# A change to a kernel

A Trainium2 kernel in Tile for eight cores. Each change is traced through the code before it is run; then its result is given, and at the end why.

## The inputs

From the reference program:

~~~python
kernel_name = 'mk_flamingo_gated_d1_seqx_r4_b375f2'
~~~

The reference program's inputs, by name, type and shape, before any split over the cores:

~~~text
x: bfloat16 [4, 512, 512]
ctx_1024: bfloat16 [4, 512, 256]
g_xattn: bfloat16 [1]
g_ffn: bfloat16 [1]
L0_xattn_in_proj_w: bfloat16 [512, 256]
L0_xattn_conv_w: bfloat16 [512, 4]
L0_xattn_conv_b: bfloat16 [512]
L0_xattn_x_proj_w: bfloat16 [48, 512]
L0_xattn_dt_proj_w: bfloat16 [512, 16]
L0_xattn_dt_proj_b: bfloat16 [512]
L0_xattn_A_log: bfloat16 [512, 16]
L0_xattn_D: bfloat16 [512]
L0_ffn_W1: bfloat16 [7, 512, 512]
L0_ffn_Wg: bfloat16 [7, 512, 512]
L0_ffn_W2: bfloat16 [7, 512, 512]
L0_ffn_Ws1: bfloat16 [512, 512]
L0_ffn_Wsg: bfloat16 [512, 512]
L0_ffn_Ws2: bfloat16 [512, 512]
L0_ffn_gate_w: bfloat16 [512, 7]
L0_ffn_gate_b: bfloat16 [7]
L0_ffn_biases: bfloat16 [7]
~~~

## The kernel

This version passes the check below. Parts that the changes do not touch are left out, as marked.

~~~python
import concourse.bass as bass
from concourse import mybir
from concourse.masks import make_identity
from concourse.kernels.custom_comms.mesh import tile_mesh_alltoall_device, tile_mesh_allgather_device
BF = mybir.dt.bfloat16
F32 = mybir.dt.float32
U32 = mybir.dt.uint32
I32 = mybir.dt.int32
ACT = mybir.ActivationFunctionType
ALU = mybir.AluOpType
AX = mybir.AxisListType
GROUPS = [list(range(8))]
B, L, DX, DM, NS, DR = 4, 512, 512, 256, 16, 16
NE = 7
CHUNKS = [(0, 256), (256, 256)]
# ... lines 16 to 23 left out
def kernel(tc, ins, outs):
    nc = tc.nc
    out = outs[0]
    V, S, G, T = nc.vector, nc.scalar, nc.gpsimd, nc.tensor
    from contextlib import ExitStack
    with ExitStack() as es:
        const = es.enter_context(tc.sbuf_pool(name="const", bufs=1))
        work = es.enter_context(tc.sbuf_pool(name="work", bufs=2))
        dram = es.enter_context(tc.tile_pool(name="dram", bufs=1, space=bass.MemoryType.DRAM))
        psm = es.enter_context(tc.psum_pool(name="psm", bufs=1))
        ssm_sb = tc.sbuf_pool(name="ssm_sb", bufs=1)
        sp = ssm_sb.__enter__()
        S.preload_act_table_set("exp_and_others")
        order = tc.manual_schedule()
        order.__enter__()
        ctx_sb = sp.tile([128, 4, DM], BF, name="ctx_sb")
        w_sb = sp.tile([128, 2, 2, DM], BF, name="w_sb")
        nc.sync.dma_start(out=w_sb[:], in_=ins["L0_xattn_in_proj_w"][:, :].rearrange("(h p t) d -> p h t d", h=2, t=2))
        S.dma_start(out=ctx_sb[:], in_=ins["ctx_1024"][0].rearrange("(t p) d -> p t d", p=128))
        cw_bf = sp.tile([128, 2, 2, 4], BF, name="cw_bf")
        nc.sync.dma_start(out=cw_bf[:], in_=ins["L0_xattn_conv_w"][:, :].rearrange("(h p t) k -> p h t k", h=2, t=2))
        xp_sb = sp.tile([48, 512], BF, name="xp_sb")
        S.dma_start(out=xp_sb[:], in_=ins["L0_xattn_x_proj_w"][:, :])
        cb_row = sp.tile([128, 512], BF, name="cb_row")
        G.memset(cb_row[:], 0.0)
        nc.sync.dma_start(out=cb_row[0:1, :], in_=ins["L0_xattn_conv_b"][:].unsqueeze(0))
        dtw_sb = sp.tile([128, 2, DR], BF, name="dtw_sb")
        S.dma_start(out=dtw_sb[:], in_=ins["L0_xattn_dt_proj_w"][:, :].rearrange("(p t) r -> p t r", t=2))
        dtwT = sp.tile([DR + 1, 128, 2], BF, name="dtwT")
        nc.sync.dma_start(out=dtwT[DR:DR + 1, :, :].rearrange("o p t -> o (p t)"), in_=ins["L0_xattn_dt_proj_b"][:].unsqueeze(0))
        alog = sp.tile([128, 2, NS], BF, name="alog")
        S.dma_start(out=alog[:], in_=ins["L0_xattn_A_log"][:, :].rearrange("(p t) r -> p t r", t=2))
        bias_bc = const.tile([128, 8], BF, name="bias_bc")
        V.memset(bias_bc[:], -1e30)
        ident = const.tile([128, 128], BF, name="ident")
        make_identity(nc, ident[:])
        pidx_i = const.tile([128, 1], I32, name="pidx_i")
        G.iota(pidx_i[:], pattern=[[0, 1]], base=0, channel_multiplier=1)
        pid = nc.sync.partition_id()
        half_v = nc.vector.partition_id() // 4
        G.dma_start(out=bias_bc[:, 0:NE], in_=ins["L0_ffn_biases"][:].unsqueeze(0).broadcast_to([128, NE]))
        g_bf = const.tile([128, 2], BF, name="g_bf")
        G.dma_start(out=g_bf[:, 0:1], in_=ins["g_xattn"][:].unsqueeze(0).broadcast_to([128, 1]))
        G.dma_start(out=g_bf[:, 1:2], in_=ins["g_ffn"][:].unsqueeze(0).broadcast_to([128, 1]))
        D_bf = sp.tile([128, 2], BF, name="D_bf")
        G.dma_start(out=D_bf[:], in_=ins["L0_xattn_D"][:].rearrange("(p t) -> p t", t=2))
        gb_col = const.tile([NE, 1], BF, name="gb_col")
        G.dma_start(out=gb_col[:], in_=ins["L0_ffn_gate_b"][:].unsqueeze(1))
        gw_sb = sp.tile([128, 4, NE], BF, name="gw_sb")
        G.dma_start(out=gw_sb[:], in_=ins["L0_ffn_gate_w"][:, :].rearrange("(k p) e -> p k e", p=128))
        xflat = ins["x"][:, :, :].rearrange("b l d -> (b l) d")
        z_sb = sp.tile([128, 2, 512], BF, name="z_sb")
        nc.sync.dma_start(out=z_sb[:], in_=xflat[bass.ds((pid % 4) * 512 + (pid // 4) * 256, 256), :].rearrange("(p t) d -> p t d", t=2))
        xt_sb = []
        for c, (l0, Lc) in enumerate(CHUNKS):
            n = Lc // 8
            xt = const.tile([4 * n, 512], BF, name=f"xt{c}")
            for b in range(4):
                nc.sync.dma_start(out=xt[b * n:(b + 1) * n, :], in_=ins["x"][b, bass.ds(l0 + pid * n, n), :])
            xt_sb.append(xt)
        w1s, wgs, w2s = [None] * 8, [None] * 8, [None] * 8
        def load_slot(s, srcs, pool=None, **kw):
            for lst, nm, src in zip((w1s, wgs, w2s), ("w1", "wg", "w2"), srcs):
                t = (pool or const).tile([128, 4, 512], BF, name=f"{nm}_{s}")
                nc.sync.dma_start(out=t[:], in_=src, **kw)
                lst[s] = t
        def load_routed(s, pool=None, **kw):
            e = nc.sync.value_load(bidx[0:1, s:s + 1], min_val=0, max_val=NE - 1)
            load_slot(s, [ins[k][bass.ds(e, 1), :, :].rearrange("o (k p) h -> p (o k) h", p=128) for k in ("L0_ffn_W1", "L0_ffn_Wg", "L0_ffn_W2")], pool, **kw)
        def load_all_weights():
            load_slot(7, [ins[k][:, :].rearrange("(k p) h -> p k h", p=128) for k in ("L0_ffn_Ws1", "L0_ffn_Wsg", "L0_ffn_Ws2")])
            for s in range(3):
                load_routed(s)
        ssm_ps = tc.psum_pool(name="ssm_ps", bufs=1)
        sps = ssm_ps.__enter__()
        def misc(shape, name, dt=F32, bufs=2):
            return psm.tile(shape, dt, name=name, tag="misc", bufs=bufs)
        mhalf = const.tile([128, 1], F32, name="mhalf")
        V.memset(mhalf[:], -0.5)
        halves = sp.tile([128, 256], BF, name="halves")
        G.memset(halves[:], 0.5)
        xpad = sp.tile([128, 4, 3 + 512], BF, name="xpad")
        V.memset(xpad[:, :, 0:3], 0.0)
        pidx = const.tile([128, 1], F32, name="pidx")
        V.tensor_copy(pidx[:], pidx_i[:])
        I4 = sp.tile([128, 128, 4], BF, name="I4")
        V.tensor_copy(I4[:], ident[:].unsqueeze(2).broadcast_to([128, 128, 4]))
        I16 = sp.tile([128, 128, NS], BF, name="I16")
        G.tensor_copy(I16[:], ident[:].unsqueeze(2).broadcast_to([128, 128, NS]))
        dtlo = []
        for c, (l0, Lc) in enumerate(CHUNKS):
            dl = sp.tile([DR + 1, Lc], BF, name=f"dtlo{c}")
            G.memset(dl[:], 1.0)
            dtlo.append(dl)
        warm = sp.tile([128, 128], BF, name="warm")
        V.memset(warm[:], 0.0)
        wps = misc([128, 128], "wps")
        for i in range(20):
            T.matmul(wps[:], warm[:], warm[:], start=True, stop=True)
        V.tensor_scalar(cw_bf[:], cw_bf[:], 0.5, None, op0=ALU.mult)
        diagcw = sp.tile([128, 4, 128, 4], BF, name="diagcw")
        def mk_diag(e):
            V.tensor_tensor(diagcw[:, e], I4[:], cw_bf[:, e // 2, e % 2, :].unsqueeze(1).broadcast_to([128, 128, 4]), op=ALU.mult)
        mk_diag(0)
        WT = sp.tile([128, 2, 4, 128], BF, name="WT")
        ctxT = sp.tile([128, 2, 512], BF, name="ctxT")
        for dk in range(2):
            pt = sps.tile([128, 4, 128], BF, name="ptw", tag="dbu", bufs=2)
            for e in range(4):
                T.transpose(pt[:, e, :], w_sb[:, e // 2, e % 2, dk * 128:(dk + 1) * 128], ident[:])
            (S.copy if dk else V.tensor_copy)(WT[:, dk], pt[:])
        for hl_ in range(2):
            pt = misc([128, 2, 2, 128], "pt", BF)
            for q in range(2):
                lt = hl_ * 2 + q
                for dk in range(2):
# ... lines 140 to 154 stand in the diff
                e = ep * 2 + q
# ... lines 156 to 198 stand in the diff
            for i in range(2):
                cb_t = sp.tile([128, NS // 2, Lc], BF, name=f"cbc{c}_{i}")
# ... lines 201 to 217 stand in the diff
        def dt_mm(c):
# ... lines 219 to 294 stand in the diff
            G.tensor_copy(Dv[:], D_bf[:])
            for t in range(2):
# ... lines 297 to 312 stand in the diff
            for kt in range(4):
                T.transpose(gq[:, kt, :], gw_sb[:, kt, :], ident[:])
            gT = sp.tile([NE, 4, 128], BF, name="gT")
            S.copy(gT[:], gq[:])
            gp = misc([128, 4, NE], "gp")
            for kt in range(4):
# ... lines 319 to 373 stand in the diff
            n = Lc // 8
            tk = 4 * n
            xp_ = misc([tk, 512], "x1p")
            T.matmul(xp_[:], ident[0:tk, 0:tk], xt_sb[c][:], start=True, stop=False, skip_group_check=True)
            rv = work.tile([128, 2, 2, 4, n], BF, name="rv")
            for h in range(2):
                V.tensor_copy(rv[:, h], recv[:, h * 4:(h + 1) * 4].rearrange("p b t l -> p t b l"))
            for kt in range(4):
                T.matmul(xp_[:, bass.ds((kt // 2) * 256 + kt % 2, 128, step=2)], rv[:, kt // 2, kt % 2].rearrange("p b l -> p (b l)"), ident[:], start=False, stop=(kt == 3), skip_group_check=True)
            st = work.tile([tk, 6], F32, name="st2")
            V.bn_stats(st[:], xp_[:])
            x1 = const.tile([tk, 512], F32, name=f"x1{c}")
            S.copy(x1[:], xp_[:])
            mv = work.tile([tk, 2], F32, name="mv2")
            V.bn_aggr(mv[:], st[:])
            ve = work.tile([tk, 1], F32, name="ve")
            V.tensor_scalar(ve[:], mv[:, 1:2], 1e-5, None, op0=ALU.add)
            r = work.tile([tk, 1], F32, name="r")
            G.tensor_tensor(r[:], ve[:], mhalf[0:tk, 0:1], op=ALU.pow)
            xr = work.tile([tk, 512], BF, name="xr")
            V.tensor_scalar(xr[:], xp_[:], mv[:, 0:1], r[:], op0=ALU.subtract, op1=ALU.mult)
            xnp = misc([128, 4, tk], "xnp", BF)
            for kt in range(4):
                T.transpose(xnp[:, kt, :], xr[:, kt * 128:(kt + 1) * 128], ident[0:tk, 0:tk])
            xn = const.tile([128, 4, tk], BF, name=f"xnT{c}")
            S.copy(xn[:], xnp[:])
            lg = misc([tk, NE], "lg")
            for kt in range(4):
                T.matmul(lg[:], xn[:, kt, :], gwp[:, kt, :], start=(kt == 0), stop=False)
            T.matmul(lg[:], gb_col[:].broadcast_to([NE, tk]), sel8[0:NE, 0:NE], start=False, stop=True)
            mx = work.tile([tk, 1], F32, name="mx")
            V.tensor_reduce(mx[:], lg[:], axis=AX.X, op=ALU.max, negate=True)
            pe = work.tile([tk, 8], F32, name="pe")
            G.memset(pe[:], 0.0)
            ps_ = work.tile([tk, 1], F32, name="psx")
            S.activation(pe[:, 0:NE], lg[:], ACT.Exp, bias=mx[:], accum_out=ps_[:])
            rp = work.tile([tk, 1], F32, name="rp")
            V.reciprocal(rp[:], ps_[:])
            bi = work.tile([tk, 8], F32, name="bi")
            V.scalar_tensor_tensor(bi[:], pe[:], rp[:], bsort[0:tk, :], op0=ALU.mult, op1=ALU.add)
            b8 = work.tile([tk, 8], F32, name="b8")
            V.max(b8[:], bi[:])
            wm = work.tile([tk, 8], F32, name="wm")
            ws = work.tile([tk, 1], F32, name="ws")
            V.scalar_tensor_tensor(wm[:], bi[:], b8[:, 2:3], pe[:], op0=ALU.is_ge, op1=ALU.mult, accum_out=ws[:])
            V.reciprocal(ws[:], ws[:])
            wf = work.tile([tk, 8], BF, name="wf")
            V.tensor_scalar(wf[:], wm[:], ws[:], tgh[0:tk, 1:2], op0=ALU.mult, op1=ALU.mult)
            V.tensor_copy(wf[:, 7:8], tgh[0:tk, 1:2])
            wb = const.tile([128, 8, tk], BF, name=f"wbc{c}")
            for q in range(2):
                wbp = misc([128, 4, tk], "wbp")
                for j in range(4):
                    s = q * 4 + j
                    T.matmul(wbp[:, j, :], wf[:, s:s + 1].broadcast_to([tk, 128]), ident[0:tk, 0:tk], start=True, stop=True)
                S.copy(wb[:, q * 4:(q + 1) * 4, :], wbp[:])
            x1s[c], xnT[c], wbc[c] = x1, xn, wb
            outp[c] = pool.tile([tk, 512], F32, name=f"outp{c}", tag=f"outp{c}", bufs=1)
        def expert(c, s, first):
            tk = CHUNKS[c][1] // 2
            xw = work.tile([128, 4, tk], BF, name="xw")
            (V if c == 0 else G).tensor_tensor(xw[:], xnT[c][:], wbc[c][:, s, :].unsqueeze(1).broadcast_to([128, 4, tk]), op=ALU.mult)
            hid = work.tile([128, 4, tk], BF, name="hid")
            for hp in range(2):
                hps = misc([128, 2, 2, tk], "hps")
                for q in range(2):
                    ht = hp * 2 + q
                    for i, (w, xx) in enumerate(((w1s, xnT[c]), (wgs, xw))):
                        for kt in range(4):
                            T.matmul(hps[:, i, q, :], w[s][:, kt, ht * 128:(ht + 1) * 128], xx[:, kt, :], start=(kt == 0), stop=(kt == 3))
                th = work.tile([128, 2, tk], BF, name="eth")
                S.activation(th[:], hps[:, 0], ACT.Tanh, scale=0.5)
                sl = work.tile([128, 2, tk], BF, name="esl")
                V.scalar_tensor_tensor(sl[:], th[:], 1.0, hps[:, 0], op0=ALU.add, op1=ALU.mult)
                V.tensor_tensor(hid[:, hp * 2:hp * 2 + 2, :], sl[:], hps[:, 1], op=ALU.mult)
            for ht in range(4):
                T.matmul(outp[c][:], hid[:, ht, :], w2s[s][:, ht, :], start=(first and ht == 0), stop=False, skip_group_check=True)
        def finish(c, tail):
            l0, Lc = CHUNKS[c]
            n = Lc // 8
            tk = 4 * n
            ob = tail.tile([tk, 512], BF, name=f"ob{c}")
            V.tensor_tensor(ob[:], outp[c][:], x1s[c][:], op=ALU.add)
            ev = tail.tile([tk, 8, 512], BF, name=f"every{c}")
            tile_mesh_allgather_device(tc, ev[:], ob[:], "R p f -> S p R f", replica_groups=GROUPS)
# ... lines 459 to 484 stand in the diff
        ssm_sb.__exit__(None, None, None)
        with tc.psum_pool(name="tail_ps", bufs=1) as tps, tc.sbuf_pool(name="tail_sb", bufs=1) as tail:
# ... lines 487 to 493 stand in the diff
            for s in range(3, NE):
                with tc.If(nact > s):
                    for c in range(2):
                        expert(c, s, False)
            for c in range(2):
                finish(c, tail)
~~~

## The check

Each version is built for the chip and then run in the instruction-level simulator with its race detector on. The run must end, and the outputs must be finite and agree with the reference within bounds. A version can fail by a data race, a semaphore race, a deadlock, NaN or inf, wrong values, a read of memory that it has not written, or a refusal by the build. The simulator fills memory that was never written with NaN and refuses most reads of bytes that still belong to an earlier tile. Tile gives a tile its slot at its first write; tiles of one tag take their slots in the order in which the code first writes them, while other ready work may be reordered; a deadlock over slots is found when the kernel is built.

## Change 1, to the kernel above

~~~diff
--- before.py
+++ after.py
@@ -140,15 +140,19 @@
                     T.transpose(pt[:, dk, q, :], ctx_sb[:, lt, dk * 128:(dk + 1) * 128], ident[:])
             (S.copy if hl_ else V.tensor_copy)(ctxT[:, :, hl_ * 256:hl_ * 256 + 256], pt[:].rearrange("p a b c -> p a (b c)"))
         u = [sp.tile([128, 4, Lc], BF, name=f"u{c}") for c, (l0, Lc) in enumerate(CHUNKS)]
-        def in_proj(c):
-            l0, Lc = CHUNKS[c]
-            for ep in range(2):
-                xp2 = sps.tile([128, 2, Lc], F32, name="xip", tag="dbu", bufs=2)
-                for q in range(2):
-                    for dk in range(2):
-                        T.matmul(xp2[:, q, :], WT[:, dk, ep * 2 + q, :], ctxT[:, dk, l0:l0 + Lc], start=(dk == 0), stop=(dk == 1))
-                (S.copy if ep else V.tensor_copy)(xpad[:, ep * 2:ep * 2 + 2, 3 + l0:3 + l0 + Lc], xp2[:])
-        def conv(c, ep):
+        xips = {}
+        def in_proj_mm(c, ep):
+            l0, Lc = CHUNKS[c]
+            xp2 = sps.tile([128, 2, Lc], F32, name="xip", tag="dbu", bufs=2)
+            for q in range(2):
+                for dk in range(2):
+                    T.matmul(xp2[:, q, :], WT[:, dk, ep * 2 + q, :], ctxT[:, dk, l0:l0 + Lc], start=(dk == 0), stop=(dk == 1))
+            xips[c, ep] = xp2
+        def in_proj_ev(c, ep, cp):
+            l0, Lc = CHUNKS[c]
+            cp(xpad[:, ep * 2:ep * 2 + 2, 3 + l0:3 + l0 + Lc], xips[c, ep][:])
+        xcs = {}
+        def conv_mm(c, ep):
             l0, Lc = CHUNKS[c]
             xc = misc([128, 2, Lc], "xc")
             for q in range(2):
@@ -156,43 +160,73 @@
                 for k in range(4):
                     T.matmul(xc[:, q, :], diagcw[:, e, :, k], xpad[:, e, l0 + k:l0 + k + Lc], start=(k == 0), stop=False)
                 T.matmul(xc[:, q, :], cb_row[:, bass.ds((e // 2) * 256 + e % 2, 128, step=2)], halves[:, 0:Lc], start=False, stop=True)
-            th = work.tile([128, 2, Lc], BF, name="th")
+            xcs[c, ep] = xc
+        def conv_th(c, ep):
+            xc = xcs[c, ep]
+            th = work.tile([128, 2, CHUNKS[c][1]], BF, name="th")
             S.activation(th[:], xc[:], ACT.Tanh)
+            xcs[c, ep] = xc, th
+        def conv_u(c, ep):
+            xc, th = xcs[c, ep]
             V.scalar_tensor_tensor(u[c][:, ep * 2:ep * 2 + 2, :], th[:], 1.0, xc[:], op0=ALU.add, op1=ALU.mult)
-        in_proj(0)
+        for ep in range(2):
+            in_proj_mm(0, ep)
+            in_proj_ev(0, ep, S.copy if ep else V.tensor_copy)
         xpT = sp.tile([128, 4, 48], BF, name="xpT")
         xq = sps.tile([128, 4, 48], BF, name="xq", tag="y", bufs=1)
         for e in range(4):
             T.transpose(xq[:, e, :], xp_sb[:, bass.ds((e // 2) * 256 + e % 2, 128, step=2)], ident[0:48, 0:48])
         mk_diag(1)
-        conv(0, 0)
+        conv_mm(0, 0)
+        An = sp.tile([128, 2, NS], F32, name="An")
+        S.activation(An[:], alog[:], ACT.Exp)
+        tg = const.tile([128, 2], F32, name="tg")
+        S.activation(tg[:], g_bf[:], ACT.Tanh)
+        conv_th(0, 0)
+        mk_diag(2)
+        mk_diag(3)
+        conv_mm(0, 1)
+        conv_th(0, 1)
+        S.preload_act_table_set("natural_log_exp_and_others")
         V.tensor_copy(xpT[:], xq[:])
         dq = sps.tile([DR, 2, 128], BF, name="dq", tag="y", bufs=1)
         for t in range(2):
             T.transpose(dq[:, t, :], dtw_sb[:, t, :], ident[:])
-        mk_diag(2)
-        mk_diag(3)
-        conv(0, 1)
+        for ep in range(2):
+            in_proj_mm(1, ep)
+        sts = []
+        st = work.tile([128, 6], F32, name="st")
+        V.bn_stats(st[:], z_sb[:, 0, :])
+        sts.append(st)
+        conv_u(0, 0)
         V.tensor_copy(dtwT[0:DR, :, :].rearrange("r p t -> r t p"), dq[:])
-        in_proj(1)
-        An = sp.tile([128, 2, NS], F32, name="An")
-        S.activation(An[:], alog[:], ACT.Exp)
-        tg = const.tile([128, 2], F32, name="tg")
-        S.activation(tg[:], g_bf[:], ACT.Tanh)
-        S.preload_act_table_set("natural_log_exp_and_others")
+        conv_u(0, 1)
         bsort = const.tile([128, 8], BF, name="bsort")
         bidx = const.tile([128, 8], U32, name="bidx")
         uo, cbc, BT = [], [], []
         a0 = {}
-        def xproj_dt(c):
+        xds, bts = {}, {}
+        def xproj_mm(c):
             l0, Lc = CHUNKS[c]
             xd = misc([48, Lc], "xd")
             for e in range(4):
                 T.matmul(xd[:], xpT[:, e, :], u[c][:, e, :], start=(e == 0), stop=(e == 3))
-            dl = dtlo[c]
-            V.tensor_copy(dl[0:DR, :], xd[0:DR, :])
+            nq = Lc // 128
+            bt = misc([128, nq, NS], "bt")
+            for q in range(nq):
+                for e in range(4):
+                    T.matmul(bt[:, q, :], u[c][:, e, q * 128:(q + 1) * 128], xpT[:, e, 16:32], start=(e == 0), stop=(e == 3))
+            xds[c], bts[c] = xd, bt
+        def xproj_dtlo(c):
+            V.tensor_copy(dtlo[c][0:DR, :], xds[c][0:DR, :])
+        def xproj_bc(c):
+            l0, Lc = CHUNKS[c]
+            nq = Lc // 128
+            bt_sb = sp.tile([128, nq, NS], BF, name=f"BT{c}")
+            S.copy(bt_sb[:], bts[c][:])
+            BT.append(bt_sb)
             crow = sp.tile([48, Lc], BF, name=f"crow{c}")
-            S.copy(crow[32:48, :], xd[32:48, :])
+            S.copy(crow[32:48, :], xds[c][32:48, :])
             crow_d = dram.tile([NS, Lc], BF, name=f"crow_d{c}")
             nc.sync.dma_start(out=crow_d[:], in_=crow[32:48, :])
             parts = []
@@ -201,17 +235,8 @@
                 nc.sync.dma_start(out=cb_t[:], in_=crow_d[i * 8:(i + 1) * 8, :].unsqueeze(0).broadcast_to([128, NS // 2, Lc]))
                 parts.append(cb_t)
             cbc.append(parts)
-        def xproj_b(c):
-            l0, Lc = CHUNKS[c]
-            nq = Lc // 128
-            bt = misc([128, nq, NS], "bt")
-            for q in range(nq):
-                for e in range(4):
-                    T.matmul(bt[:, q, :], u[c][:, e, q * 128:(q + 1) * 128], xpT[:, e, 16:32], start=(e == 0), stop=(e == 3))
-            bts = sp.tile([128, nq, NS], BF, name=f"BT{c}")
-            S.copy(bts[:], bt[:])
-            BT.append(bts)
-            o = sp.tile([128, 2, Lc], BF, name=f"uo{c}")
+        def own_u(c):
+            o = sp.tile([128, 2, CHUNKS[c][1]], BF, name=f"uo{c}")
             V.tensor_copy(o[:], u[c][:, bass.ds(half_v * 2, 2), :])
             uo.append(o)
         delta, du, duT, dps, xms = [], [], [], [], []
@@ -219,76 +244,87 @@
             l0, Lc = CHUNKS[c]
             dp = misc([128, 2, Lc], "dp")
             dps.append(dp)
+            for t in range(2):
+                T.matmul(dp[:, t, :], dtwT[:, :, t], dtlo[c][:], start=True, stop=True)
+        def dt_clamp(c):
+            l0, Lc = CHUNKS[c]
             xm = sp.tile([128, 2, Lc], F32, name=f"xm{c}")
             xms.append(xm)
             for t in range(2):
-                T.matmul(dp[:, t, :], dtwT[:, :, t], dtlo[c][:], start=True, stop=True)
+                V.tensor_scalar(xm[:, t, :], dps[c][:, t, :], 30.0, None, op0=ALU.min)
+            delta.append(sp.tile([128, 2, Lc], F32, name=f"delta{c}"))
+            du.append(sp.tile([128, 2, Lc], BF, name=f"du{c}"))
+            duT.append(sp.tile([128, Lc // 128, 2, 128], BF, name=f"duT{c}"))
+        def soft_act(c):
             for t in range(2):
-                V.tensor_scalar(xm[:, t, :], dp[:, t, :], 30.0, None, op0=ALU.min)
-        def mk_db(c, q, eng):
-            d = sp.tile([128, 128, NS], BF, name=f"db{c}_{q}")
-            eng.tensor_tensor(d[:], I16[:], BT[c][:, q, :].unsqueeze(1).broadcast_to([128, 128, NS]), op=ALU.mult)
-            db[c][q] = d
-        def soft(c):
-            l0, Lc = CHUNKS[c]
-            nq = Lc // 128
-            dl = sp.tile([128, 2, Lc], F32, name=f"delta{c}")
-            dd = sp.tile([128, 2, Lc], BF, name=f"du{c}")
-            dT = sp.tile([128, nq, 2, 128], BF, name=f"duT{c}")
-            xm = xms[c]
+                S.activation(xms[c][:, t, :], xms[c][:, t, :], ACT.Exp)
             for t in range(2):
-                S.activation(xm[:, t, :], xm[:, t, :], ACT.Exp)
+                S.activation(xms[c][:, t, :], xms[c][:, t, :], ACT.Ln, bias=1.0)
+        def soft_max(c, t):
+            V.tensor_tensor(delta[c][:, t, :], dps[c][:, t, :], xms[c][:, t, :], op=ALU.max)
+        def mk_du(c, t, eng):
+            eng.tensor_tensor(du[c][:, t, :], delta[c][:, t, :], uo[c][:, t, :], op=ALU.mult)
+        tps_ = {}
+        def duT_mm(c, t):
+            nq = CHUNKS[c][1] // 128
+            tp = misc([128, nq, 128], "tp", BF)
+            for q in range(nq):
+                T.transpose(tp[:, q, :], du[c][:, t, q * 128:(q + 1) * 128], ident[:])
+            tps_[c, t] = tp
+        def duT_ev(c, t, cp):
+            cp(duT[c][:, :, t, :], tps_[c, t][:])
+        def mk_a0(c):
             for t in range(2):
-                S.activation(xm[:, t, :], xm[:, t, :], ACT.Ln, bias=1.0)
-                V.tensor_tensor(dl[:, t, :], dps[c][:, t, :], xm[:, t, :], op=ALU.max)
-                (V if c == 0 else G).tensor_tensor(dd[:, t, :], dl[:, t, :], uo[c][:, t, :], op=ALU.mult)
-                tp = misc([128, nq, 128], "tp", BF)
-                for q in range(nq):
-                    T.transpose(tp[:, q, :], dd[:, t, q * 128:(q + 1) * 128], ident[:])
-                (V.tensor_copy if c == 0 else S.copy)(dT[:, :, t, :], tp[:])
-            delta.append(dl)
-            du.append(dd)
-            duT.append(dT)
-            if c:
-                for t in range(2):
-                    a = sp.tile([128, NS], BF, name=f"a0_{c}_{t}")
-                    S.activation(a[:], An[:, t, :], ACT.Exp, scale=dl[:, t, 0:1])
-                    a0[c, t] = a
-        db = [{} for _ in CHUNKS]
-        sts = []
-        for t in range(2):
-            st = work.tile([128, 6], F32, name="st")
-            V.bn_stats(st[:], z_sb[:, t, :])
-            sts.append(st)
+                a = sp.tile([128, NS], BF, name=f"a0_{c}_{t}")
+                S.activation(a[:], An[:, t, :], ACT.Exp, scale=delta[c][:, t, 0:1])
+                a0[c, t] = a
+        db = [[sp.tile([128, 128, NS], BF, name=f"db{c}_{q}") for q in range(Lc // 128)] for c, (l0, Lc) in enumerate(CHUNKS)]
+        def mk_db(c, q, n0, n1, eng):
+            eng.tensor_tensor(db[c][q][:, :, n0:n1], I16[:, :, n0:n1], BT[c][:, q, n0:n1].unsqueeze(1).broadcast_to([128, 128, n1 - n0]), op=ALU.mult)
+        xproj_mm(0)
         V.tensor_scalar(An[:], An[:], -1.0, None, op0=ALU.mult)
         tgh = const.tile([128, 2], F32, name="tgh")
         V.tensor_scalar(tgh[:], tg[:], 0.5, None, op0=ALU.mult)
-        xproj_dt(0)
-        xproj_b(0)
+        xproj_dtlo(0)
         dt_mm(0)
+        xproj_bc(0)
+        own_u(0)
+        dt_clamp(0)
+        in_proj_ev(1, 0, S.copy)
+        for g in range(4):
+            mk_db(0, 1, 4 * g, 4 * g + 4, G)
+        mk_db(0, 0, 0, 4, V)
+        soft_act(0)
+        for t in range(2):
+            soft_max(0, t)
+            mk_du(0, t, V)
+            duT_mm(0, t)
+        for t in range(2):
+            duT_ev(0, t, V.tensor_copy)
         V.max_with_indices(bsort[:], bidx[:], bias_bc[:])
-        mk_db(0, 1, G)
-        mk_db(0, 0, V)
-        soft(0)
+        st = work.tile([128, 6], F32, name="st")
+        V.bn_stats(st[:], z_sb[:, 1, :])
+        sts.append(st)
+        in_proj_ev(1, 1, V.tensor_copy)
         load_all_weights()
-        order.__exit__(None, None, None)
-        tc.no_sync_barrier()
-        act_order = tc.manual_schedule(engines={mybir.EngineType.Activation})
-        act_order.__enter__()
         sz = sp.tile([128, 2, 512], BF, name="sz")
-        def make_sz():
-            for t in range(2):
-                mv = work.tile([128, 2], F32, name="mv")
-                V.bn_aggr(mv[:], sts[t][:])
-                ve = work.tile([128, 1], F32, name="zve")
-                V.tensor_scalar(ve[:], mv[:, 1:2], 1e-5, None, op0=ALU.add)
-                rs = work.tile([128, 1], F32, name="rs")
-                G.tensor_tensor(rs[:], ve[:], mhalf[:], op=ALU.pow)
-                zn = work.tile([128, 512], BF, name="zn")
-                G.tensor_scalar(zn[:], z_sb[:, t, :], mv[:, 0:1], rs[:], op0=ALU.subtract, op1=ALU.mult)
-                zt = work.tile([128, 512], BF, name="zt")
-                S.activation(zt[:], zn[:], ACT.Tanh, scale=0.5)
-                V.scalar_tensor_tensor(sz[:, t, :], zt[:], 1.0, zn[:], op0=ALU.add, op1=ALU.mult)
+        zns, zts = [], []
+        def sz_norm(t):
+            mv = work.tile([128, 2], F32, name="mv")
+            V.bn_aggr(mv[:], sts[t][:])
+            ve = work.tile([128, 1], F32, name="zve")
+            V.tensor_scalar(ve[:], mv[:, 1:2], 1e-5, None, op0=ALU.add)
+            rs = work.tile([128, 1], F32, name="rs")
+            G.tensor_tensor(rs[:], ve[:], mhalf[:], op=ALU.pow)
+            zn = work.tile([128, 512], BF, name="zn")
+            V.tensor_scalar(zn[:], z_sb[:, t, :], mv[:, 0:1], rs[:], op0=ALU.subtract, op1=ALU.mult)
+            zns.append(zn)
+        def sz_th(t):
+            zt = work.tile([128, 512], BF, name="zt")
+            S.activation(zt[:], zns[t][:], ACT.Tanh, scale=0.5)
+            zts.append(zt)
+        def sz_mul(t):
+            V.scalar_tensor_tensor(sz[:, t, :], zts[t][:], 1.0, zns[t][:], op0=ALU.add, op1=ALU.mult)
         diagD = sp.tile([128, 2, 128], BF, name="diagD")
         def make_route_consts():
             Dv = const.tile([128, 2], F32, name="Dv")
@@ -297,16 +333,17 @@
                 G.tensor_scalar(diagD[:, t, :], ident[:], Dv[:, t:t + 1], None, op0=ALU.mult)
         make_route_consts()
         thr = const.tile([128, 1], F32, name="thr")
-        V.tensor_scalar(thr[:], bsort[:, 2:3], -1.001, None, op0=ALU.add)
         cand = const.tile([128, 8], F32, name="cand")
         nact_f = const.tile([128, 1], F32, name="nact_f")
-        V.tensor_scalar(cand[:], bsort[:], thr[:], 0.0, op0=ALU.is_ge, op1=ALU.add, accum_out=nact_f[:])
         nact_i = const.tile([128, 1], I32, name="nact_i")
-        V.tensor_copy(nact_i[:], nact_f[:])
         bidx_f = const.tile([128, 8], F32, name="bidx_f")
-        V.tensor_copy(bidx_f[:], bidx[:])
         sel8 = const.tile([8, 8], BF, name="sel8")
-        V.tensor_scalar(sel8[:], bidx_f[0:8, :], pidx[0:8, :], None, op0=ALU.is_equal)
+        def make_order():
+            V.tensor_scalar(thr[:], bsort[:, 2:3], -1.001, None, op0=ALU.add)
+            V.tensor_scalar(cand[:], bsort[:], thr[:], 0.0, op0=ALU.is_ge, op1=ALU.add, accum_out=nact_f[:])
+            V.tensor_copy(nact_i[:], nact_f[:])
+            V.tensor_copy(bidx_f[:], bidx[:])
+            V.tensor_scalar(sel8[:], bidx_f[0:8, :], pidx[0:8, :], None, op0=ALU.is_equal)
         gwp = const.tile([128, 4, NE], BF, name="gwp")
         def make_gate():
             gq = misc([NE, 4, 128], "gq", BF)
@@ -319,55 +356,68 @@
                 T.matmul(gp[:, kt, :], gT[:, kt, :], sel8[0:NE, 0:NE], start=True, stop=True)
             S.copy(gwp[:], gp[:])
         a0h = {}
-        def ssm(c, hooks={}):
-            l0, Lc = CHUNKS[c]
-            GN = 1024 // Lc
-            nq = Lc // 128
-            per_bank = 512 // Lc
-            last = c == len(CHUNKS) - 1
-            send = const.tile([128, 8, 2, Lc // 8], BF, name=f"send{c}")
-            for t in range(2):
-                if not last:
-                    a0h[c + 1, t] = const.tile([128, NS], BF, name=f"a0h{c}_{t}")
-                pend = []
-                y = sps.tile([128, Lc], F32, name="y", tag="y", bufs=1)
-                T.matmul(y[:], diagD[:, t, :], uo[c][:, t, :], start=True, stop=False)
-                for g in range(NS // GN):
-                    dA = sp.tile([128, GN, Lc], F32, name="dA", bufs=6)
-                    G.memset(dA[:, :, 0:1], 0.0)
-                    for j in range(GN):
-                        S.activation(dA[:, j, 1:Lc], delta[c][:, t, 1:Lc], ACT.Exp, scale=An[:, t, g * GN + j:g * GN + j + 1])
-                    if (t, g) in hooks:
-                        hooks[t, g]()
-                    pb = sps.tile([128, GN, Lc], F32, name="pb", tag="dbu", bufs=2)
-                    for j in range(GN // per_bank):
-                        n0 = g * GN + j * per_bank
-                        js = slice(j * per_bank, (j + 1) * per_bank)
-                        for q in range(nq):
-                            T.matmul(pb[:, js, q * 128:(q + 1) * 128], duT[c][:, q, t, :], db[c][q][:, :, n0:n0 + per_bank].rearrange("p l n -> p n l"),
-                                     start=(q == 0), stop=(q == nq - 1 and not c), skip_group_check=True)
-                        if c:
-                            T.matmul(pb[:, js, 0:1], ident[:], a0h[c, t][:, n0:n0 + per_bank].unsqueeze(2), start=False, stop=True, skip_group_check=True)
-                    h = sp.tile([128, GN, Lc], BF, name="h", bufs=4)
-                    V.tensor_tensor_scan(h[:].rearrange("p a b -> p (a b)"), dA[:].rearrange("p a b -> p (a b)"),
-                                         pb[:].rearrange("p a b -> p (a b)"), 0.0, op0=ALU.mult, op1=ALU.add)
-                    gs = slice(g * GN, (g + 1) * GN)
-                    pend.append((gs, h))
-                    if (c + 1, t) in a0:
-                        for ps, ph in pend:
-                            G.tensor_tensor(a0h[c + 1, t][:, ps], a0[c + 1, t][:, ps], ph[:, :, Lc - 1], op=ALU.mult)
-                        pend = []
-                    hc = sp.tile([128, GN, Lc], BF, name="hc", bufs=3)
-                    G.tensor_tensor(hc[:], h[:], cbc[c][g * GN // 8][:, (g * GN) % 8:(g * GN) % 8 + GN, :], op=ALU.mult)
-                    for j in range(GN):
-                        n = g * GN + j
-                        T.matmul(y[:], ident[:], hc[:, j, :], start=False, stop=(n == NS - 1))
-                V.scalar_tensor_tensor(send[:, :, t, :], y[:].rearrange("p (s l) -> p s l", s=8), tgh[:, 0:1],
-                                       sz[:, t, l0:l0 + Lc].rearrange("p (s l) -> p s l", s=8), op0=ALU.mult, op1=ALU.mult)
-            recv = const.tile([128, 8, 2, Lc // 8], BF, name=f"recv{c}")
-            tile_mesh_alltoall_device(tc, recv[:].rearrange("p a b c -> p a (b c)"), send[:].rearrange("p a b c -> p a (b c)"),
+        GN = 4
+        NG = NS // GN
+        groups = [(c, t, g) for c in range(len(CHUNKS)) for t in range(2) for g in range(NG)]
+        dAs, pbs, hs, hcs, ys, sends, recvs = {}, {}, {}, {}, {}, {}, {}
+        def mk_dA(i):
+            c, t, g = groups[i]
+            Lc = CHUNKS[c][1]
+            dA = sp.tile([128, GN, Lc], F32, name="dA", bufs=6)
+            G.memset(dA[:, :, 0:1], 0.0)
+            for j in range(GN):
+                S.activation(dA[:, j, 1:Lc], delta[c][:, t, 1:Lc], ACT.Exp, scale=An[:, t, g * GN + j:g * GN + j + 1])
+            dAs[i] = dA
+        def mk_dBu(i):
+            c, t, g = groups[i]
+            Lc = CHUNKS[c][1]
+            nq, per_bank = Lc // 128, 512 // Lc
+            pb = sps.tile([128, GN, Lc], F32, name="pb", tag="dbu", bufs=2)
+            for j in range(GN // per_bank):
+                n0 = g * GN + j * per_bank
+                js = slice(j * per_bank, (j + 1) * per_bank)
+                for q in range(nq):
+                    T.matmul(pb[:, js, q * 128:(q + 1) * 128], duT[c][:, q, t, :], db[c][q][:, :, n0:n0 + per_bank].rearrange("p l n -> p n l"),
+                             start=(q == 0), stop=(q == nq - 1 and not c), skip_group_check=True)
+                if c:
+                    T.matmul(pb[:, js, 0:1], ident[:], a0h[c, t][:, n0:n0 + per_bank].unsqueeze(2), start=False, stop=True, skip_group_check=True)
+            pbs[i] = pb
+        def scan(i):
+            c, t, g = groups[i]
+            h = sp.tile([128, GN, CHUNKS[c][1]], BF, name="h", bufs=6)
+            V.tensor_tensor_scan(h[:].rearrange("p a b -> p (a b)"), dAs[i][:].rearrange("p a b -> p (a b)"),
+                                 pbs[i][:].rearrange("p a b -> p (a b)"), 0.0, op0=ALU.mult, op1=ALU.add)
+            hs[i] = h
+        def mk_hc(i):
+            c, t, g = groups[i]
+            gs = slice(g * GN, (g + 1) * GN)
+            hc = sp.tile([128, GN, CHUNKS[c][1]], BF, name="hc", bufs=3)
+            G.tensor_tensor(hc[:], hs[i][:], cbc[c][g * GN // 8][:, (g * GN) % 8:(g * GN) % 8 + GN, :], op=ALU.mult)
+            hcs[i] = hc
+        def carry(i):
+            c, t, g = groups[i]
+            gs = slice(g * GN, (g + 1) * GN)
+            if (c + 1, t) not in a0h:
+                a0h[c + 1, t] = const.tile([128, NS], BF, name=f"a0h{c}_{t}")
+            G.tensor_tensor(a0h[c + 1, t][:, gs], a0[c + 1, t][:, gs], hs[i][:, :, CHUNKS[c][1] - 1], op=ALU.mult)
+        def mk_y(i):
+            c, t, g = groups[i]
+            Lc = CHUNKS[c][1]
+            if g == 0:
+                ys[c, t] = sps.tile([128, Lc], F32, name="y", tag="y", bufs=1)
+                T.matmul(ys[c, t][:], diagD[:, t, :], uo[c][:, t, :], start=True, stop=False)
+            for j in range(GN):
+                T.matmul(ys[c, t][:], ident[:], hcs[i][:, j, :], start=False, stop=(g == NG - 1 and j == GN - 1))
+        def mk_send(c, t):
+            l0, Lc = CHUNKS[c]
+            if t == 0:
+                sends[c] = const.tile([128, 8, 2, Lc // 8], BF, name=f"send{c}")
+            V.scalar_tensor_tensor(sends[c][:, :, t, :], ys[c, t][:].rearrange("p (s l) -> p s l", s=8), tgh[:, 0:1],
+                                   sz[:, t, l0:l0 + Lc].rearrange("p (s l) -> p s l", s=8), op0=ALU.mult, op1=ALU.mult)
+        def a2a(c):
+            recvs[c] = const.tile([128, 8, 2, CHUNKS[c][1] // 8], BF, name=f"recv{c}")
+            tile_mesh_alltoall_device(tc, recvs[c][:].rearrange("p a b c -> p a (b c)"), sends[c][:].rearrange("p a b c -> p a (b c)"),
                                       "R p S f -> S p R f", replica_groups=GROUPS)
-            return recv
         x1s, xnT, wbc, outp = {}, {}, {}, {}
         def route(c, recv, pool):
             l0, Lc = CHUNKS[c]
@@ -459,26 +509,44 @@
             for b in range(4):
                 eng = nc.sync if b % 2 else nc.scalar
                 eng.dma_start(out=out[b, l0:l0 + Lc, :].rearrange("(r j) d -> j r d", r=8), in_=ev[b * n:(b + 1) * n])
-        def first():
-            S.preload_act_table_set("exp_and_others")
-            conv(1, 0)
-            conv(1, 1)
-            make_sz()
-            make_gate()
-        def second():
-            S.preload_act_table_set("natural_log_exp_and_others")
-            xproj_dt(1)
-            xproj_b(1)
-            dt_mm(1)
-            soft(1)
-        def third():
-            mk_db(1, 0, V)
-            mk_db(1, 1, V)
-            S.preload_act_table_set("exp_and_others")
-            act_order.__exit__(None, None, None)
-        r0 = ssm(0, {(0, 1): first, (0, 3): second, (1, 1): third})
-        r1 = ssm(1)
-        route(0, r0, psm)
+        extra = {
+            -1: [lambda: mk_db(0, 0, 4, 8, V)],
+            0: [lambda: conv_mm(1, 0), lambda: S.preload_act_table_set("exp_and_others"), lambda: conv_th(1, 0), lambda: sz_norm(0),
+                lambda: mk_db(0, 0, 8, 16, V), make_order],
+            1: [lambda: conv_u(1, 0), lambda: conv_mm(1, 1), lambda: conv_th(1, 1), lambda: sz_norm(1)],
+            2: [lambda: conv_u(1, 1), lambda: xproj_mm(1), lambda: sz_th(0), lambda: sz_th(1), lambda: S.preload_act_table_set("natural_log_exp_and_others")],
+            3: [lambda: xproj_dtlo(1), lambda: dt_mm(1), lambda: xproj_bc(1), lambda: own_u(1), lambda: sz_mul(0)],
+            4: [lambda: dt_clamp(1), lambda: soft_act(1), lambda: sz_mul(1)],
+            5: [lambda: soft_max(1, 0), lambda: soft_max(1, 1), lambda: mk_du(1, 0, V), lambda: mk_du(1, 1, V), lambda: duT_mm(1, 0), lambda: duT_mm(1, 1),
+                lambda: duT_ev(1, 0, S.copy), lambda: duT_ev(1, 1, S.copy), lambda: mk_a0(1), lambda: S.preload_act_table_set("exp_and_others"),
+                lambda: [carry(j) for j in range(6)]],
+            6: [lambda: mk_db(1, 0, 0, 8, V), lambda: mk_db(1, 1, 0, 8, V)],
+            7: [lambda: mk_db(1, 0, 8, 16, V), lambda: mk_db(1, 1, 8, 16, V), make_gate],
+        }
+        LA, LB, LY = 2, 1, 2
+        n_g = len(groups)
+        for i in range(-LA, n_g + LY + 1):
+            if 0 <= i + LA < n_g and groups[i + LA][0] < len(delta):
+                mk_dA(i + LA)
+            if 0 <= i + LB < n_g and i + LB >= 0:
+                mk_dBu(i + LB)
+            if 0 <= i < n_g:
+                scan(i)
+                mk_hc(i)
+                if groups[i][0] + 1 < len(CHUNKS) and (groups[i][0] + 1, groups[i][1]) in a0:
+                    carry(i)
+            k = i - LY
+            if 0 <= k < n_g:
+                mk_y(k)
+                c, t, g = groups[k]
+                if g == NG - 1:
+                    mk_send(c, t)
+                    if t == 1:
+                        a2a(c)
+            for f in extra.get(i, ()):
+                f()
+        order.__exit__(None, None, None)
+        route(0, recvs[0], psm)
         for s in (7, 0, 1, 2):
             expert(0, s, s == 7)
         ssm_ps.__exit__(None, None, None)
@@ -487,7 +555,7 @@
             nact_s = nc.sync.value_load(nact_i[0:1, 0:1], min_val=3, max_val=7)
             for s in range(3, NE):
                 load_routed(s, tail, cond=nact_s > s, bounds_check="skip_entire_dma")
-            route(1, r1, tps)
+            route(1, recvs[1], tps)
             for s in (7, 0, 1, 2):
                 expert(1, s, s == 7)
             nact = nc.values_load(nact_i[0:1, 0:1], min_val=3, max_val=7)
~~~

### Trace

1. Hunks in order.
 - In/conv split: `in_proj_mm/ev`, `conv_mm/th/u`; tags `dbu` (2 slots), `misc` (2), work `th`.
 - Prelude: `mk_diag`, `An`, `tg`, `dq` (tag `y`, 1 slot) reordered; `in_proj_mm(1, ep)` leaves two `xip` tiles open.
 - `xproj_mm/dtlo/bc`, `own_u`, `dt_mm`, `dt_clamp`, soft pieces; `mk_db` by n-slices.
 - `sz_*`, `make_order` become functions; `no_sync_barrier` and `act_order` are removed.
 - `ssm` becomes per-group functions over 16 `groups`; `h` goes from 4 to 6 slots; `order` now covers the whole loop.
 - The hook functions become the `extra` table, with LA, LB, LY = 2, 1, 2; `recvs` replaces `r0`, `r1`.

2. `dbu` slots. The two `ptw` tiles and then the two chunk-0 `xip` tiles are evacuated in place. `in_proj_mm(1,0)` and `(1,1)` take both slots until `in_proj_ev(1, 0, S.copy)` and `in_proj_ev(1, 1, V.tensor_copy)`. Does anything ask for `dbu` in between? The next request is `mk_dBu(0)` at i=-1, after both evacuations. In the loop, `mk_dBu(i+1)` at trip i stands before `scan(i)`, so pb(i) and pb(i+1) are live and pb(i-1) was scanned one trip earlier. Two slots are enough.

3. `misc` slots in the prelude. xc(0,0) and xc(0,1) are both open until `conv_u(0,0)` and `conv_u(0,1)`; `xproj_mm(0)` follows both, and xd and bt take the slots. Then `dt_mm(0)` asks for a third tile, dp, while the lines `S.copy(bt_sb[:], bts[c][:])` and `S.copy(crow[32:48, :], xds[c][32:48, :])` come later, in `xproj_bc(0)`. Is this a cycle? TensorE waits at dp for a release. ScalarE's two copies need only xd and bt, whose matmuls precede dp on TensorE, and `dtlo` on VectorE needs only xd. No ScalarE instruction before those copies reads dp. With order kept per engine, as `engines={...}` in the old code suggests, ScalarE frees the slot and TensorE goes on. Only a strict order across engines would make it a deadlock, and the printed lines do not show one. This is the riskiest slot step.

4. The rest of `misc`. tp(0,0) takes the slot beside dp; `soft_max(0, 1)` frees dp before tp(0,1). In `extra`, xc(1,0) is opened at 0 and freed by `conv_u(1,0)` at 1; xc(1,1) is freed at 2 before `xproj_mm(1)`. At 3, dp repeats the form of step 3: ScalarE then holds only the Exp work of `mk_dA(5)` ahead, with no wait on dp. At 5 both `soft_max` calls precede both `duT_mm(1, t)`. `make_gate` at 7 finds both slots free in turn.

5. `h` slots and `carry`. Trips 0 to 5 write h0..h5, six slots, all retained for `[carry(j) for j in range(6)]` at the end of trip 5. scan(6) reuses h0 and waits for GpSimd's carry(0), which waits for `mk_a0(1)`, which waits for `soft_max(1, ·)`; all of these stand ahead of scan(6) on their queues. For i=6 and 7 the key `(1, 1)` is in `a0`, so `carry(i)` runs in the trip itself. Each j in 0..7 is carried exactly once, four slices for each t.

6. `mk_dBu` operands. pb0 reads n 0:4, from `mk_db(0, 0, 0, 4, V)`; pb1 at trip 0 reads 4:8, written at -1; pb2 at trip 1 reads 8:12, written at 0. `db[0][1]` is complete through four GpSimd calls. Chunk 1: pb8 at trip 7 reads n 0:4, written at 6, and `a0h[1,0]`, carried at 5. pb10 at trip 9 reads 8:12, written at 7. pb12 at trip 11 needs carry(4); carry(4..7) are all finished by trip 7. `duT[1]` is filled at 5. No slice is read unwritten.

7. `mk_dA` guard: `groups[i + LA][0] < len(delta)`. Could a group be skipped? Group 8 comes at trip 6; `dt_clamp(1)` appended the second delta at 4 and `soft_max(1, t)` filled it at 5. The six dA slots cover at most three live tiles.

8. `hc` and `y`. At trip i, `mk_hc(i)` precedes `mk_y(i-2)`: hc(i), hc(i-1) and hc(i-2) are live, exactly three, and hc(i-3) was released at trip i-1. Tag `y`: k=3 at trip 5 ends with `mk_send(0,0)`, then k=4 at trip 6 starts the next tile; `sz_mul(0)` at 3 and `sz_mul(1)` at 4 come earlier. The last trip is i=18 with k=16, outside the range; k=15 at 17 sends chunk 1. The start flag stays on the diagD matmul, and stop is at g=3, j=3.

9. PSUM banks: pb is 4·256·4 = 4096 B, two banks, so `dbu` has 4, `misc` 2, `y` 1, and `outp0` in psm 1: eight in all. The accumulation flags in pb are as before: q=0 clears the bank's bits and q=1 overwrites, consistent with the Trainium skill's page on PSUM.

10. SBUF bytes, since `h` grows by 2·2048 = 4096.
 - const: weights 49152, xt 2048, x1 4096, xnT 2048, wbc 4096, send and recv 4096, small about 800: 66.3 thousand.
 - work: 16384 plus about 1100.
 - sp: dA 24576, db 16384, cbc 16384, h 12288, hc 6144, xm and delta 8192, u 4096, diagcw 4096, I16 4096, xpad 4120, the remainder about 27300: near 127700.

 The total is about 211.6 thousand, against about 212,800 (about 208 KiB). It fits by about 1.2 thousand; hidden allocations of the collectives are not printed.

11. Operands and tables. Moving zn and `mk_du(1, ·)` to VectorE gives SBUF operands with F32 pointer scalars, all starting at partition 0. `carry` and `mk_hc` on GpSimd read SBUF only, as required. Table order: tanh in `conv_th(1, ·)` and `sz_th` lies between the preloads of exp_and_others (0) and natural_log_exp (2); Ln at 4 lies before the return to exp_and_others at 5.

12. Other first reads: `conv_mm(1, 0)` reads xpad columns 256..514, written by both evacuation groups. Chunk-0 convolutions read columns up to 258, while chunk 1 writes from 259. `sel8` is made at 0, before `make_gate` at 7; `bidx` is written before `load_all_weights`. `diagD` precedes `mk_y(0)`. The work tags st, mv, zn, zt and th each have two live tiles at most, within two slots.

13. Weighing: no wrong index, unwritten read or cycle follows from the printed lines. The riskiest new access is the first write of dp in `dt_mm`, issued with both misc slots held; the later ScalarE copies, which do not depend on dp, close it. Next is the narrow SBUF margin. A pass is the forecast.

Verdict before the run: it passes the check (chance of passing: 71 in 100).

### Result

The version passed the check.

## Why change 1 passed

A near version read memory that it had not written, or went out of bounds:

~~~text
concourse.bass_interp.WorkerFailure: Worker process crashed during simulation: 1 (exit code 1), 2 (exit code 1), 3 (exit code 1), 4 (exit code 1), 5 (exit code 1), 6 (exit code 1), 7 (exit code 1), 8 (exit code 1)
Worker 1 raised RuntimeError: Attempt to read data for sbuf tensor db0_0_309 (id: 46) accessed memory that's uninitialized
(The other workers' errors are in this exception's `raised`, and on stderr.)
~~~

From that version to this one:

~~~diff
--- before.py
+++ after.py
@@ -511,15 +511,15 @@
                 eng.dma_start(out=out[b, l0:l0 + Lc, :].rearrange("(r j) d -> j r d", r=8), in_=ev[b * n:(b + 1) * n])
         extra = {
+            -1: [lambda: mk_db(0, 0, 4, 8, V)],
             0: [lambda: conv_mm(1, 0), lambda: S.preload_act_table_set("exp_and_others"), lambda: conv_th(1, 0), lambda: sz_norm(0),
-                lambda: mk_db(0, 0, 4, 8, V), make_order],
-            1: [lambda: conv_u(1, 0), lambda: conv_mm(1, 1), lambda: conv_th(1, 1), lambda: sz_norm(1), lambda: mk_db(0, 0, 8, 16, V)],
+                lambda: mk_db(0, 0, 8, 16, V), make_order],
+            1: [lambda: conv_u(1, 0), lambda: conv_mm(1, 1), lambda: conv_th(1, 1), lambda: sz_norm(1)],
             2: [lambda: conv_u(1, 1), lambda: xproj_mm(1), lambda: sz_th(0), lambda: sz_th(1), lambda: S.preload_act_table_set("natural_log_exp_and_others")],
-            3: [lambda: xproj_dtlo(1), lambda: dt_mm(1), lambda: xproj_bc(1), lambda: own_u(1)],
-            4: [lambda: dt_clamp(1), lambda: soft_act(1)],
+            3: [lambda: xproj_dtlo(1), lambda: dt_mm(1), lambda: xproj_bc(1), lambda: own_u(1), lambda: sz_mul(0)],
+            4: [lambda: dt_clamp(1), lambda: soft_act(1), lambda: sz_mul(1)],
             5: [lambda: soft_max(1, 0), lambda: soft_max(1, 1), lambda: mk_du(1, 0, V), lambda: mk_du(1, 1, V), lambda: duT_mm(1, 0), lambda: duT_mm(1, 1),
                 lambda: duT_ev(1, 0, S.copy), lambda: duT_ev(1, 1, S.copy), lambda: mk_a0(1), lambda: S.preload_act_table_set("exp_and_others"),
-                lambda: [carry(j) for j in range(6)],
-                lambda: sz_mul(0)],
-            6: [lambda: mk_db(1, 0, 0, 8, V), lambda: mk_db(1, 1, 0, 8, V), lambda: sz_mul(1)],
+                lambda: [carry(j) for j in range(6)]],
+            6: [lambda: mk_db(1, 0, 0, 8, V), lambda: mk_db(1, 1, 0, 8, V)],
             7: [lambda: mk_db(1, 0, 8, 16, V), lambda: mk_db(1, 1, 8, 16, V), make_gate],
         }
~~~

The case turns on a code rule: every slice of a shared tile must be written in an earlier trip, or earlier in the same trip, than its reader. In each trip the loop issues `mk_dBu(i + LB)` before `for f in extra.get(i, ())`, so an entry of `extra` at trip i is too late for a read by `mk_dBu` in that trip.

With LB = 1, trip 0 issues group 1, whose matmuls read n 4:8 of `db[0][0]`. The prelude writes 0:4 only. The line `-1: [lambda: mk_db(0, 0, 4, 8, V)]` writes 4:8 one trip earlier than that read. Trip 1 reads 8:12, and trip 0 now holds `mk_db(0, 0, 8, 16, V)`.

The near version had 4:8 in entry 0 and 8:16 in entry 1, each behind its reader. Its message, a read of `db0_0_309` that is "uninitialized", names that tile; the first slice hit is likely 4:8.

The same hunk moves `sz_mul(0)` from 5 to 3. Trip 5 calls `mk_send(0,0)` before its extras, so the near version would also have read `sz` unwritten. That failure was not reached (not run).

On a chip. No chip run of this version is shown, and a pass in the simulator leaves that open.

The trace in hindsight. Step 6 decided it: "pb1 at trip 0 reads 4:8, written at -1" and "pb2 at trip 1 reads 8:12, written at 0" are exactly the slices the near version wrote late. Step 8 closes the `sz` reads.

Step 11 is false where `mk_du(1, ·)` is given "F32 pointer scalars": it is a `tensor_tensor` of `delta` and `uo`, with no scalar; only zn takes `mv` and `rs`. Step 13 ranks dp above the db slices, the risk the near run met.

The sums in step 9 recount correctly. The parts in step 10, as rounded there, add to about 211.5 thousand against its 211.6, and the margin stays at about 1.2 thousand; the conclusion that it fits is unchanged. The pass settles step 3's doubt about dp's slot and step 10's about space. Those two steps leaned on builder order and on allocations not printed.

To carry over. When a kernel is turned into a software pipeline with a table of side work, place each table entry against the exact point of the trip where the lookahead stage reads its slice, since an entry for the same trip may run after the read.
